# A change to a kernel

A Trainium2 kernel in raw Bass. Each change is traced through the code before it is run; then its result is given, and at the end why.

## The inputs

From the reference program:

~~~python
kernel_name = 'mk_audio_tower_d2_tok_audfeat256_r4_90d58b'
~~~

The reference program's inputs, by name, type and shape:

~~~text
x: float32 [64, 375, 64]
L0_tok_W_in: float32 [2, 64, 64]
L0_tok_b_in: float32 [2, 64]
L0_tok_W_out: float32 [2, 64, 64]
L0_tok_b_out: float32 [2, 64]
L0_tok_core_diag: float32 [64]
L0_tok_conv_filter: float32 [15]
L0_attn_w_qkv: float32 [192, 64]
L0_attn_w_proj: float32 [64, 64]
L0_attn_qn_w: float32 [2]
L0_attn_kn_w: float32 [2]
L0_ffn_gate_w: float32 [64, 16]
L0_ffn_gate_b: float32 [16]
L0_ffn_w1: float32 [16, 64, 128]
L0_ffn_b1: float32 [16, 128]
L0_ffn_w2: float32 [16, 128, 64]
L0_ffn_b2: float32 [16, 64]
L0_ffn_gamma: float32 [64]
L0_ffn_beta: float32 [64]
L1_attn_qkv_w: float32 [192, 64]
L1_attn_qkv_b: float32 [192]
L1_attn_q_gamma: float32 [8]
L1_attn_q_beta: float32 [8]
L1_attn_k_gamma: float32 [8]
L1_attn_k_beta: float32 [8]
L1_attn_proj_w: float32 [64, 64]
L1_attn_proj_b: float32 [64]
L1_ffn_attention_mask: float32 [8, 1, 1, 1024]
L1_ffn_wr: float32 [64, 1]
L1_ffn_br: float32 [1]
L1_ffn_w1: float32 [64, 256]
L1_ffn_b1: float32 [256]
L1_ffn_w2: float32 [256, 64]
L1_ffn_b2: float32 [64]
~~~

## The kernel

This version passes the check below. Parts that the changes do not touch are left out, as marked.

~~~python
from contextlib import ExitStack
import concourse.bass as bass
from concourse import mybir
F32 = mybir.dt.float32
BF16 = mybir.dt.bfloat16
I32 = mybir.dt.int32
U32 = mybir.dt.uint32
ALU = mybir.AluOpType
ACT = mybir.ActivationFunctionType
AX_X = mybir.AxisListType.X
P = 128
PAIRS = 32
# ... lines 13 to 15 left out
T = 188
TP = T // 2
S1 = T - P
UNIT = T + S1
H0, HD0 = 32, 2
H1, HD1 = 8, 8
TERMS = 6
ROWS0 = TERMS * HD0 + 3
E, TOPK_E, F_E = 16, 2, 128
KEEP = int(T * 0.3)
ROUNDS = KEEP // 8
# ... lines 27 to 33 left out
class Steps:
    def __init__(self, sem, names):
        self.sem, self.names, self.next = sem, names, 0
        self.index = {n: k for k, n in enumerate(names)}
        assert len(self.index) == len(names)
    def step(self, name):
        assert self.names[self.next % len(self.names)] == name, (name, self.names[self.next % len(self.names)])
        self.next += 1
        return self.sem, 1
    def of(self, name, i):
        return self.sem, i * len(self.names) + (self.index[name] + 1)
# ... lines 45 to 48 left out
PE_FIRST = ["xT", "tok0", "tok1", "tok2", "tok3", "conv", "hn0T", "qk0", "v0"] + [f"zT{f}" for f in range(8)]
ACT_FIRST = ["x0", "x1", "x2", "x2s", "x3", "x4", "h0", "hn0Tc", "qk0c", "qk0s", "v0c", "q1", "k1", "c1", "q2", "k2", "c2", "q3", "k3", "c3"]
ACT_FIRST += [f"zTc{f}" for f in range(8)]
DVE_FIRST = ln_steps("a") + ["hn0"] + newton("b") + ["qr", "qw", "qkp", "self", "negc"]
# ... lines 53 to 73 left out
DVE_TOPK = [x for k in range(CHUNKS) for x in [n for n in DVE_TOPK if n.startswith(f"k{k}r")] + [f"kept{k}"]]
PE_BACK = ([f"{x}{k}" for k in range(CHUNKS) for x in ("pt0_", "pt1_", "pv")]
           + ["y1T", "yn1T", "proj1", "h3T", "route", "ffz0", "ffz1", "ffo", "ffT"])
ACT_BACK = ([f"{x}{k}" for k in range(CHUNKS) for x in ("pc0_", "pc1_")]
# ... lines 78 to 86 stand in the diff
        def sb(name, shape, dt=F32):
            return ctx.enter_context(nc.sbuf_tensor(name, shape, dt))
        def ps(name, shape, dt=F32):
# ... lines 90 to 148 left out
        hn0 = sb("hn0", [TP, 4, D])
        hn1 = sb("hn1", [TP, 4, D])
        hn2 = sb("hn2", [TP, 4, D])
        hn0T = sb("hn0T", [P, T])
# ... lines 153 to 171 left out
        vp0 = [sb(f"vp0{m}", [P, 2, 1048]) for m in range(2)]
# ... lines 173 to 201 left out
        pt = [sb("pt0", [P, T + D + P]), sb("pt1", [S1, T + D + P])]
# ... lines 203 to 235 left out
        ps_x = ps("ps_x", [P, 512])
        ps_y = ps("ps_y", [P, 512])
        ps_u = ps("ps_u", [P, 512])
        ps_v = ps("ps_v", [P, 512])
        def bank(n):
            return ps_s[n // 2][:, n % 2, :]
# ... lines 242 to 258 left out
        pe_a = Steps(sem("pe_first"), PE_FIRST)
        act_a = Steps(sem("act_first"), ACT_FIRST)
# ... lines 261 to 288 left out
        def _(sp):
            sp.wait_ge(zeroed, 1)
            def load(dst, src):
                sp.dma_start(dst, src).then_inc(loaded, 16)
# ... lines 293 to 337 left out
            def load_x(i):
                before(sp, pe_a, "xT", i)
# ... lines 340 to 384 left out
        def _(pe):
            pe.wait_ge(loaded, n_loads)
            pe.wait_ge(const_pool, 1)
            for n, nat in enumerate((nat0, nat1)):
                for t in range(2):
                    pe.transpose(ps_x[:, 192 * n + 96 * t:192 * n + 96 * t + 96],
                                 nat[:, t].rearrange("r u c -> r (u c)"), ident[0:96, 0:96])
            for n in range(2):
                last = pe.transpose(ps_x[:, 384 + D * n:384 + D * n + D],
# ... lines 394 to 398 left out
            def first_xT(i):
                pe.wait_ge(x_loaded, 32 * i + 32)
                for j in range(3):
                    last = pe.transpose(ps_x[:, XT * j:XT * j + XT], x_in[:, j].rearrange("p u c -> p (u c)"),
                                        ident[0:XT, 0:XT])
                last.then_inc(*pe_a.step("xT"))
            def first_dense(i, n):
                name, rhs = (("x0", x0), ("x1", x1), ("x2s", x2s))[n]
                pe.wait_ge(*act_a.of(name, i))
                pe.matmul(ps_x[:, 0:T_IN], tok_w[:, n, :], rhs, start=True, stop=True).then_inc(*pe_a.step(f"tok{n}"))
            def first_tok3(i):
                pe.wait_ge(*act_a.of("x3", i))
                for j in range(3):
                    o = ps_x[0:XT, P * j:P * j + P]
                    pe.matmul(o, x3[:, XT * j:XT * j + XT], tok_w[:, 3, :], start=True, stop=False)
                    last = pe.matmul(o, ones[:, 0:XT], tok_brow[:].rearrange("a u c -> a (u c)"), start=False, stop=True)
                last.then_inc(*pe_a.step("tok3"))
            def first_conv(i):
                pe.wait_ge(*act_a.of("x4", i))
                for t in range(2):
                    for j in range(2):
                        last = pe.matmul(ps_x[0:TP, P * t:P * t + P], toeplitz[:, t + j, TP * t:TP * t + TP],
                                         x4[:, t + j, :], start=(j == 0), stop=(j == 1))
# ... lines 422 to 439 stand in the diff
                    return
                if e == FIRST_XT:
                    first_xT(i)
                elif e in FIRST_DENSE:
                    first_dense(i, FIRST_DENSE.index(e))
                elif e == FIRST_TOK3:
# ... lines 446 to 458 stand in the diff
                        c = T * j + TP * t
                        last = pe.transpose(o[:, c:c + TP], z[:, 2 * t + u, 4 * half + j, :], ident_b[0:TP, 0:TP])
                last.then_inc(*pe_a.step(f"zT{f}"))
            def attention0(i, done):
                pe.wait_ge(*act_a.of("zTc7", i))
                before(pe, act_s, f"sc{CHUNKS - 1}b", i)
                def scores(n):
# ... lines 466 to 468 left out
                    for b in range(2):
# ... lines 470 to 472 left out
                        for a in range(2):
# ... lines 474 to 476 left out
                            last = pe.matmul(o[0:S1, UNIT * a + T:UNIT * a + UNIT], kT0[rows, u, j, P:T],
                                             qT0[rows, u, j, P:T], start=True, stop=True)
                    last.then_inc(*pe_f.step(f"sc{n}"))
                def values(n):
                    u, m = n // 8, n % 8
                    pe.wait_ge(*pool_f.of(f"sel{n}", i))
                    for c in range(4):
                        w = slice(32 * (4 * m + c), 32 * (4 * m + c) + 32)
                        pe.matmul(ps_y[32 * c:32 * c + 32, T * u:T * u + T], vp0[0][:, u, w], e0[:, n % 2, c, 0:T],
                                  start=(m == 0), stop=False, skip_group_check=True)
                    for c in range(4):
                        w = slice(32 * (4 * m + c), 32 * (4 * m + c) + 32)
                        last = pe.matmul(ps_y[32 * c:32 * c + 32, T * u + P:T * u + T], vp0[1][0:S1, u, w],
                                         e0[0:S1, n % 2, c, T:UNIT], start=False, stop=(m == 7), skip_group_check=True)
                    last.then_inc(*pe_f.step(f"pv{n}"))
                for n in range(18):
# ... lines 493 to 496 left out
                    if done is not None:
                        back(done, n)
            def middle(i, prev):
                before(pe, act_s, "v1c", i)
                pe.wait_ge(*act_f.of("y0c", i))
                to_tokens(y0, ps_x).then_inc(*pe_f.step("y0T"))
                pe.wait_ge(*dve_f.of("yn0", i))
                to_features(yn, ps_x).then_inc(*pe_f.step("yn0T"))
                pe.wait_ge(*act_f.of("yn0Tc", i))
                for t in range(2):
                    last = pe.matmul(ps_x[0:TP, P * t:P * t + P], ynT[:, TP * t:TP * t + TP],
# ... lines 508 to 513 left out
                to_features64(hn1, ps_x).then_inc(*pe_f.step("hn1T"))
                pe.wait_ge(*act_f.of("hn1Tc", i))
                for n in range(4):
                    t, u = n // 2, n % 2
                    o = ps_x[0:TP, E * n:E * n + E]
# ... lines 519 to 523 left out
                o = ps_x[:].bitcast(BF16)
# ... lines 525 to 530 left out
            def experts(i, after):
                def up(e):
                    if e >= 2:
                        pe.wait_ge(*act_f.of(f"gc{e - 2}", i))
                    pe.matmul(bank(e % 2)[:, 0:2 * T], w1e[:, e, :], hn1T[:], start=True, stop=True)
                    pe.matmul(bank(2 + e % 2)[:, 0:2 * T], pick[:, e, :], gT[:], start=True, stop=True)\
                      .then_inc(*pe_f.step(f"z{e}"))
                def down(e):
                    if e == 0:
                        for s in range(3):
                            pe.matmul(ps_y[0:D, 0:2 * T], b2e[:, s, :], gT[:], start=(s == 0), stop=False,
                                      skip_group_check=True)
                    pe.wait_ge(*pool_f.of(f"hp{e}", i))
                    r = D * (e % 2)
                    pe.matmul(ps_y[r:r + D, 0:2 * T], w2e[:, e, :], hp[:, e % 2, :], start=(e == 1), stop=(e >= E - 2),
                              skip_group_check=True).then_inc(*pe_f.step(f"o{e}"))
                for e in range(E + 2):
                    if e < E:
                        up(e)
                    if e >= 2:
                        down(e - 2)
                    first(after, e)
            def rest(i, prev, after):
                if after is not None:
                    pe.wait_ge(*act_a.of("h0", after))
# ... lines 556 to 568 stand in the diff
                for t in range(2):
                    o = ps_x[0:TP, 256 * t:256 * t + 256]
                    last = pe.matmul(o, hn2T[:, TP * t:TP * t + TP], w_qkv1[:, 0:2].rearrange("p k u c -> p (k u c)"),
                                     start=True, stop=True)
# ... lines 573 to 578 stand in the diff
                        pe.wait_ge(*pool_f.of("gq1", i))
                        pe.wait_ge(*act_f.of("kqTc0", i))
                    for a in range(2):
                        for t in range(2):
                            if f < 4:
                                u, p = f // 2, 2 * (f % 2) + a
                                src = zk1[:, 2 * t + u, P * p:P * p + P]
                            else:
                                u = a
                                src = zq1[:, 2 * t + u].rearrange("p n c -> p (n c)")
                            c = T * a + TP * t
                            last = pe.transpose(bank(f % 4)[:, c:c + TP], src, ident[0:TP, 0:TP])
                    last.then_inc(*pe_f.step(f"kqT{f}"))
                pe.wait_ge(*act_f.of("kqTc4", i))
            def to_features(src, dst):
                for t in range(2):
                    last = pe.transpose(dst[:, TP * t:TP * t + TP], src[:, 2 * t:2 * t + 2].rearrange("p u c -> p (u c)"),
                                        ident[0:TP, 0:TP])
                return last
            def to_features64(src, dst):
                for n in range(4):
                    t, u = n // 2, n % 2
                    last = pe.transpose(dst[0:D, T * u + TP * t:T * u + TP * t + TP], src[:, n, :], ident[0:TP, 0:TP])
                return last
            def to_tokens(src, dst):
                for n in range(4):
                    t, u = n // 2, n % 2
                    last = pe.transpose(dst[0:TP, P * n:P * n + P], src[:, T * u + TP * t:T * u + TP * t + TP], ident[:])
# ... lines 607 to 619 left out
            def values1(i, k):
                if i is None:
# ... lines 622 to 628 left out
                for m, (m0, m1) in enumerate(((0, P), (P, T))):
# ... lines 630 to 632 left out
                    pe.transpose(ps_u[0:m1 - m0, T - D:T + D], e_s[:, k, 2, m0:m1], ident[:])
                    pe.transpose(ps_u[0:m1 - m0, 0:P], e_s[:, k, 0, m0:m1], ident[:])
                    last = pe.transpose(ps_u[0:m1 - m0, T + D:T + D + P], e_s[:, k, 1, m0:m1], ident[:])
                    last.then_inc(*pe_b.step(f"pt{m}_{k}"))
                pe.wait_ge(*act_b.of(f"pc1_{k}", i))
                for a in range(2):
                    h = 2 * p + a
                    g, j = h % 4, h // 4
                    pieces = ((T + D, 0, P), (T + D - S1, P, T)) if a else ((0, 0, T),)
                    for m, rows in enumerate((P, S1)):
# ... lines 643 to 647 left out
            def v1(i):
                pe.wait_ge(*dve_f.of("qk1b", i))
                w_v, b_v = (w[:, 2].rearrange("p u c -> p (u c)") for w in (w_qkv1, brow1))
                for o, c, n in ((ps_x[:, 0:P], slice(0, P), P), (ps_x[0:S1, P:2 * P], slice(P, T), S1)):
                    pe.matmul(o, hn2T[:, c], w_v, start=True, stop=False)
                    last = pe.matmul(o, ones[:, 0:n], b_v, start=False, stop=True)
                last.then_inc(*pe_s.step("v1"))
            def back_y1T(i):
                pe.wait_ge(*act_b.of("y1c", i))
                to_tokens(y1, ps_u).then_inc(*pe_b.step("y1T"))
            def back_yn1T(i):
                pe.wait_ge(*dve_b.of("yn1", i))
                to_features(yn1, ps_u).then_inc(*pe_b.step("yn1T"))
            def back_proj1(i):
                pe.wait_ge(*act_b.of("yn1Tc", i))
                for t in range(2):
                    o = ps_u[0:TP, P * t:P * t + P]
# ... lines 665 to 667 left out
            def back_h3T(i):
                pe.wait_ge(*dve_b.of("hn3", i))
                apart(pe, turns_pe)
                to_features64(hn3, ps_u).then_inc(*pe_b.step("h3T"))
            def back_route(i):
                pe.wait_ge(*act_b.of("h3Tc", i))
                apart(pe, turns_pe)
                pe.matmul(ps_u[0:1, 0:2 * T], wr[:], h3T[:], start=True, stop=True).then_inc(*pe_b.step("route"))
            def back_ffz(i, h):
                if h:
                    pe.wait_ge(*act_b.of("routec", i))
                pe.matmul((ps_v, ps_u)[h][:, 0:2 * T], fw1[:, h, :], h3T[:], start=True, stop=True)\
# ... lines 680 to 687 left out
            def back_ffT(i):
                pe.wait_ge(*act_b.of("ffoc", i))
                for t in range(2):
                    last = pe.transpose(ps_u[0:TP, P * t:P * t + P], ffo[:, TP * t:TP * t + TP], ident[:])
                last.then_inc(*pe_b.step("ffT"))
            def back(i, n):
                if n == BACK_Y1T:
                    back_y1T(i)
                elif n == BACK_YN1T:
                    back_yn1T(i)
                elif n == BACK_PROJ1:
                    back_proj1(i)
                elif n == BACK_H3T:
                    back_h3T(i)
                elif n == BACK_ROUTE:
                    back_route(i)
                    back_ffz(i, 0)
                elif n == BACK_FFZ1:
                    back_ffz(i, 1)
                elif n == BACK_FFO:
                    back_ffo(i)
                elif n == BACK_FFT:
                    back_ffT(i)
            def body(i, prev, done, after):
                attention0(i, done)
                middle(i, prev)
                experts(i, after)
                rest(i, prev, after)
                for k in range(CHUNKS):
                    if k == 2:
                        values1(prev, 6)
# ... lines 719 to 735 stand in the diff
            body(1, 0, None, 2)
            with pe.Fori(2, PAIRS - 1) as i:
                body(i, i - 1, i - 2, i + 1)
# ... lines 739 to 746 left out
            for t in range(2):
                last = pe.transpose(ps_x[0:TP, B * t:B * t + B], tail_s[:, TP * t:TP * t + TP], ident[0:B, 0:B])
            last.then_inc(tail_pe, 1)
        @block.scalar
        def _(act):
            act.wait_ge(const_pe, 1)
            for n, w in enumerate((w_qkv0, w_qkv1)):
                for u in range(2):
                    half = slice(D * u, D * u + D)
                    kinds = 2 + n
                    act.copy(w[half, 0:kinds, u, :], ps_x[half, 192 * n:192 * n + D * kinds].rearrange("p (k c) -> p k c", k=kinds))
            for u in range(2):
                half = slice(D * u, D * u + D)
                for a in range(2):
                    for gq in range(2):
                        act.copy(w_qkv0[half, 2, u, :].rearrange("p (jp gh b a d) -> p a gh jp b d", gh=2, b=2, a=2, d=2)[:, a, gq],
                                 ps_x[half, 128:192].rearrange("p (jp a gh b d) -> p a gh jp b d", a=2, gh=2, b=2, d=2)[:, a, gq])
            for u in range(2):
                half = slice(D * u, D * u + D)
                last = act.copy(w_proj[half, :, u, :], ps_x[half, 384:512].rearrange("p (k c) -> p k c", k=2))
# ... lines 767 to 770 left out
            def v_copy(tiles, psum, u, step, j, d):
                for m, rows in enumerate((P, S1)):
                    src = psum[0:rows, P * m + D * u:P * m + D * u + D].rearrange("p (j g d) -> p j g d", j=j, g=4)
                    last = act.copy(v_view(tiles[m], u, step, rows, 0, d), src)
                return last
            def first_dense(i, n):
                if n == 0:
                    act.wait_ge(*pe_a.of("xT", i))
                    act.copy(x0, ps_x[:, 0:T_IN]).then_inc(*act_a.step("x0"))
                elif n == 1:
                    act.wait_ge(*pe_a.of("tok0", i))
                    act.activation(x1, ps_x[:, 0:T_IN], ACT.Tanh, bias=tok_b[:, 0:1]).then_inc(*act_a.step("x1"))
                elif n == 2:
                    act.wait_ge(*pe_a.of("tok1", i))
                    act.activation(x2[:], ps_x[:, 0:T_IN], ACT.Tanh, bias=tok_b[:, 1:2]).then_inc(*act_a.step("x2"))
                    act.wait_ge(*act_a.of("x2", i))
                    act.activation(x2s, x2[:], ACT.Square).then_inc(*act_a.step("x2s"))
                else:
                    act.wait_ge(*pe_a.of("tok2", i))
                    act.activation(x3, ps_x[:, 0:T_IN], ACT.Tanh, bias=tok_b[:, 2:3]).then_inc(*act_a.step("x3"))
            def first_x4(i):
                act.wait_ge(*pe_a.of("tok3", i))
                act.activation(x4[:].rearrange("p j c -> p (j c)"), ps_x[0:XT, 0:3 * P], ACT.Tanh).then_inc(*act_a.step("x4"))
            def first_h0(i):
                act.wait_ge(*pe_a.of("conv", i))
                before(act, dve_f, "h1", i)
# ... lines 797 to 812 stand in the diff
                    return
                if e == FIRST_XT:
                    first_dense(i, 0)
                elif e in FIRST_DENSE:
                    first_dense(i, 1 + FIRST_DENSE.index(e))
                elif e == FIRST_TOK3:
# ... lines 819 to 824 stand in the diff
                return x.rearrange("p (h d) -> p h d", d=2).unsqueeze(2).broadcast_to([TP, P, n, 2])
            def rows0(i, f):
# ... lines 827 to 833 stand in the diff
                if r == 0:
                    qn, kn = (qk0[:, s].rearrange("p t c -> p (t c)") for s in range(2))
                    act.wait_ge(*dve_a.of("negc", i))
                    before(act, pe_a, "zT7", i)
                    act.copy(slots(zq, 0, 3, 1), wide(qn, 3)).then_inc(*act_a.step("q1"))
                    act.copy(slots(zk, 2, 5, 1), wide(kn, 3)).then_inc(*act_a.step("k1"))
                    act.copy(zq[:, :, 12], negc[:]).then_inc(*act_a.step("c1"))
                elif r == 1:
                    act.wait_ge(*pool_a.of("rc1", i))
                    act.copy(slots(zq, 3, 6, 2), wide(res[:, 0, 0], 2)).then_inc(*act_a.step("q2"))
                    act.copy(slots(zk, 1, 6, 4), wide(res[:, 0, 1], 2)).then_inc(*act_a.step("k2"))
                    act.copy(zq[:, :, 13], resc[:, 0]).then_inc(*act_a.step("c2"))
                else:
                    act.wait_ge(*pool_a.of("rc2", i))
                    act.copy(slots(zq, 4, 5, 1), wide(res[:, 1, 0], 1)).then_inc(*act_a.step("q3"))
                    act.copy(slots(zk, 0, 1, 1), wide(res[:, 1, 1], 1)).then_inc(*act_a.step("k3"))
                    act.copy(zq[:, :, 14], resc[:, 1]).then_inc(*act_a.step("c3"))
            def attention0(i, prev, done):
                for n in range(18):
                    if n < 16:
# ... lines 854 to 856 left out
                        src = ps_s[n % 2][:, :, 0:2 * UNIT].rearrange("p b (a c) -> p b a c", a=2)
                        dst = e0[:, n % 2].rearrange("p (b a) c -> p b a c", b=2)
                        act.activation(dst[:, :, :, 0:T], src[:, :, :, 0:T], ACT.Exp)
                        act.activation(dst[0:S1, :, :, T:UNIT], src[0:S1, :, :, T:UNIT], ACT.Exp).then_inc(*act_f.step(f"ex{n}"))
                    if prev is not None and n + 2 < CHUNKS:
                        exps1(prev, n + 2)
                    if done is not None:
                        back(done, n)
            def middle(i, prev):
                act.wait_ge(*pe_f.of("pv15", i))
                act.copy(y0[:], ps_y[:, 0:2 * T]).then_inc(*act_f.step("y0c"))
                act.wait_ge(*pe_f.of("yn0T", i))
                act.copy(ynT[:], ps_x[:, 0:T]).then_inc(*act_f.step("yn0Tc"))
# ... lines 870 to 872 left out
                act.copy(hn1T[:], ps_x[0:D, 0:2 * T]).then_inc(*act_f.step("hn1Tc"))
# ... lines 874 to 877 left out
                act.copy(gT[:], ps_x[:].bitcast(BF16)[0:3 * E, 0:2 * T]).then_inc(*act_f.step("gTc"))
            def experts(i, after):
                for e in range(E):
                    act.wait_ge(*pe_f.of(f"z{e}", i))
                    if e >= 2:
                        act.wait_ge(*pool_f.of(f"hp{e - 2}", i))
                    act.activation(hr[:, e % 2, :], bank(e % 2)[:, 0:2 * T], ACT.Relu, bias=b1e[:, e:e + 1])\
                       .then_inc(*act_f.step(f"relu{e}"))
                    act.copy(hg[:, e % 2, :], bank(2 + e % 2)[:, 0:2 * T]).then_inc(*act_f.step(f"gc{e}"))
                    first(after, e)
# ... lines 888 to 904 stand in the diff
                    dst = kT1[:, f // 2, 2 * (f % 2):2 * (f % 2) + 2, :] if f < 4 else qT1[:]
                    act.copy(dst.rearrange("p a t -> p (a t)"), bank(f % 4)[:, 0:2 * T]).then_inc(*act_f.step(f"kqTc{f}"))
            def scores1(i, k):
                before(act, dve_t, f"kept{k}", i)
                act.wait_ge(*pe_s.of(f"s{k}", i))
                act.copy(w_s[:, k, 0:2, :], ps_s[k % 2][:, :, 0:T]).then_inc(*act_s.step(f"sc{k}a"))
                for a in range(2):
                    half = slice(D * a, D * a + D)
                    last = act.copy(w_s[half, k, 2, :], ps_s[k % 2][half, a, T:2 * T])
# ... lines 914 to 920 left out
            def values1(i, k):
                if i is None:
                    return
                for m, rows in enumerate((P, S1)):
                    act.wait_ge(*pe_b.of(f"pt{m}_{k}", i))
                    act.copy(pt[m][:], ps_u[0:rows, 0:T + D + P]).then_inc(*act_b.step(f"pc{m}_{k}"))
            def v1(i):
                act.wait_ge(*pe_s.of("v1", i))
                before(act, pe_b, f"pv{CHUNKS - 1}", i)
                for u in range(2):
                    last = v_copy(vp1, ps_x, u, 137, 2, HD1)
                last.then_inc(*act_s.step("v1c"))
            def back_y1(i):
                act.wait_ge(*pe_b.of(f"pv{CHUNKS - 1}", i))
                act.copy(y1[:], ps_v[:, 0:2 * T]).then_inc(*act_b.step("y1c"))
            def back_yn1T(i):
                act.wait_ge(*pe_b.of("yn1T", i))
                act.copy(yn1T[:], ps_u[:, 0:T]).then_inc(*act_b.step("yn1Tc"))
            def back_h3T(i):
                act.wait_ge(*pe_b.of("h3T", i))
                act.copy(h3T[:], ps_u[0:D, 0:2 * T]).then_inc(*act_b.step("h3Tc"))
            def back_route(i):
# ... lines 943 to 945 left out
                act.activation(rw[:], ps_u[0:1, 0:2 * T], ACT.Identity, bias=br[:, 0:1]).then_inc(*act_b.step("routec"))
            def back_gelu(i):
                for h in range(2):
                    act.wait_ge(*pe_b.of(f"ffz{h}", i))
                    act.activation(gh[:, h, :], (ps_v, ps_u)[h][:, 0:2 * T], ACT.Gelu_apprx_tanh, bias=fb1[:, h:h + 1])\
# ... lines 951 to 954 left out
            def back_ffT(i):
# ... lines 956 to 958 left out
                act.copy(ffy[:].rearrange("p n c -> p (n c)"), ps_u[0:TP, 0:256]).then_inc(*act_b.step("ffTc"))
            def back(i, n):
                if n == BACK_Y1T:
                    back_y1(i)
                elif n == BACK_YN1T:
                    back_yn1T(i)
                elif n == BACK_H3T:
                    back_h3T(i)
                elif n == BACK_ROUTE:
                    back_route(i)
                elif n == BACK_FFZ1:
                    back_gelu(i)
                elif n == BACK_FFO:
                    back_ffo(i)
                elif n == BACK_FFT:
                    back_ffT(i)
            def body(i, prev, done, after):
                attention0(i, prev, done)
                middle(i, prev)
                experts(i, after)
                rest(i, prev, after)
                for k in range(CHUNKS):
                    if k == 2:
                        values1(prev, 6)
                    if k == 6:
                        values1(prev, 7)
# ... lines 985 to 1002 stand in the diff
                rows0(0, f)
            body(0, None, None, 1)
            body(1, 0, None, 2)
# ... lines 1006 to 1017 left out
        def _(pool):
# ... lines 1019 to 1042 left out
            def squares(i):
                pool.wait_ge(*act_a.of("qk0s", i))
                sq2 = qk0s[:].rearrange("p k t (h d) -> p (k t h) d", d=2)
                pool.tensor_tensor(rx[:], sq2[:, :, 0], sq2[:, :, 1], ALU.add).then_inc(*pool_a.step("ss"))
                pool.wait_ge(*pool_a.of("ss", i))
                apart(pool, turns_pool)
                pool.tensor_scalar(rx[:], rx[:], 1.0 / HD0, 1e-6, ALU.mult, ALU.add).then_inc(*pool_a.step("sx"))
# ... lines 1050 to 1052 left out
            def first_parts(i):
                pool.wait_ge(*act_a.of("c1", i))
                pool.tensor_tensor(r4[0][0], q4[0], slot(zq, 0), ALU.subtract).then_inc(*pool_a.step("rq1"))
                pool.tensor_tensor(r4[0][1], q4[1], slot(zk, 2), ALU.subtract).then_inc(*pool_a.step("rk1"))
                pool.tensor_tensor(resc[:, 0], negc[:], zq[:, :, 12], ALU.subtract).then_inc(*pool_a.step("rc1"))
            def second_parts(i):
                pool.wait_ge(*act_a.of("c2", i))
# ... lines 1060 to 1066 stand in the diff
                for e in range(E):
                    pool.wait_ge(*act_f.of(f"gc{e}", i))
# ... lines 1069 to 1074 stand in the diff
                pool.tensor_tensor(flat(sq1), flat(c1), flat(c1), ALU.mult).then_inc(*pool_f.step("g_sq"))
                pool.wait_ge(*dve_f.of("g_gam", i))
                for n in range(2):
                    dst = zq1[:, :, n, :].rearrange("p (t u) c -> p t u c", t=2)
                    pool.tensor_tensor(dst, c1[:, 0].rearrange("p (t u) c -> p t u c", t=2),
                                       bet1[:, 0].rearrange("p (u c) -> p u c", u=2).unsqueeze(1).broadcast_to([TP, 2, 2, D]),
                                       ALU.add).then_inc(*pool_f.step(f"gq{n}"))
# ... lines 1082 to 1087 left out
            def causal(i, units):
                for n in units:
# ... lines 1090 to 1093 left out
                    late = e0[0:S1, n % 2, :, T:UNIT]
                    pool.affine_select(late, late, [[0, 4], [1, S1]], ALU.is_ge, 0.0, base=0, channel_multiplier=-1)\
                        .then_inc(*pool_f.step(f"sel{n}"))
            def body(i, prev, after):
# ... lines 1098 to 1110 stand in the diff
            body(0, None, 1)
            body(1, 0, 2)
            with pool.Fori(2, PAIRS - 1) as i:
# ... lines 1114 to 1117 left out
        def _(dve):
# ... lines 1119 to 1123 left out
            for m in range(2):
                const(dve.memset(vp0[m][:], 0.0))
# ... lines 1126 to 1130 left out
            for m in range(2):
                for u in range(2):
                    const(dve.memset(v_view(vp0[m], u, 131, P, HD0, HD0 + 1), 1.0))
# ... lines 1134 to 1141 left out
            for s in range(2):
                const(dve.tensor_scalar(rms_w[:, s, :].rearrange("p (h d) -> p h d", d=2),
                                        rms_raw[:, s, :].unsqueeze(1).broadcast_to([TP, D, 2]),
                                        HD0 ** -0.5 if s == 0 else 1.0, None, ALU.mult))
# ... lines 1146 to 1150 left out
            const(dve.tensor_scalar(room[:], room[:], float(HD0), -SHIFT_ROOM, ALU.mult, ALU.add))
            for s in range(2):
                for dst, n in ((gam1, s), (bet1, 2 + s)):
                    const(dve.tensor_scalar(dst[:, s, :].rearrange("p (h d) -> p h d", d=HD1),
# ... lines 1155 to 1186 left out
            def centre(src, tag, i, steps):
                dve.tensor_reduce(lnt[:, 0, :], src[:], AX_X, ALU.add).then_inc(*steps.step(f"{tag}_sum"))
                dve.wait_ge(*steps.of(f"{tag}_sum", i))
                dve.scalar_tensor_tensor(cen[:], over(lnt[:, 0, :]), -1.0 / D, src[:], ALU.mult, ALU.add)\
# ... lines 1191 to 1201 left out
            def norm_tok(i):
                dve.wait_ge(*act_a.of("h0", i))
                centre(h0, "a", i, dve_a)
                dve.tensor_tensor(hn0[:], cen[:], over(lnt[:, 4, :]), ALU.mult).then_inc(*dve_a.step("hn0"))
            def roots0(i):
                dve.wait_ge(*pool_a.of("sx", i))
                rsqrt(rx[:], rr[:], rt[:], "b", i, dve_a)
# ... lines 1209 to 1279 left out
            def mixed(i):
                dve.wait_ge(*pe_f.of("moeT", i))
                v = ps_x[0:TP, :].rearrange("p (n a c) -> p n a c", n=4, a=2)
                dve.tensor_tensor(my[:], hn1[:], v[:, :, 0, :], ALU.add).then_inc(*dve_f.step("ma"))
                dve.wait_ge(*dve_f.of("ma", i))
                dve.tensor_tensor(my[:], my[:], v[:, :, 1, :], ALU.add).then_inc(*dve_f.step("mb"))
                dve.wait_ge(*dve_f.of("mb", i))
                centre(my[:], "d", i, dve_f)
                dve.tensor_tensor(mn[:], cen[:], over(lnt[:, 4, :]), ALU.mult).then_inc(*dve_f.step("dn"))
                dve.wait_ge(*dve_f.of("dn", i))
                gamma = ln_gb[:, 0, :].unsqueeze(1).broadcast_to([TP, 4, D])
                dve.tensor_tensor(mn[:], mn[:], gamma, ALU.mult).then_inc(*dve_f.step("dg"))
                dve.wait_ge(*dve_f.of("dg", i))
                dve.wait_ge(*pool_f.of("h1b", i))
                before(dve, pool_k, "h2k", i)
                dve.tensor_tensor(h2[:], mn[:], h1[:], ALU.add).then_inc(*dve_f.step("h2"))
                dve.wait_ge(*dve_f.of("h2", i))
                centre(h2, "f", i, dve_f)
                dve.tensor_tensor(hn2[:], cen[:], over(lnt[:, 4, :]), ALU.mult).then_inc(*dve_f.step("hn2"))
            def norm_heads(i, prev):
                dve.wait_ge(*pe_f.of("qk1", i))
                for t in range(2):
                    dve.tensor_tensor(qk1[:, :, 2 * t:2 * t + 2, :],
                                      ps_x[0:TP, 256 * t:256 * t + 256].rearrange("p (k u c) -> p k u c", k=2, u=2),
                                      bqk1[:].unsqueeze(2).broadcast_to([TP, 2, 2, D]), ALU.add).then_inc(*dve_f.step(("qk1a", "qk1b")[t]))
                dve.wait_ge(*dve_f.of("qk1b", i))
                groups = lambda t: t.rearrange("p k n (h d) -> p (k n h) d", d=HD1)
                dve.tensor_reduce(n1[:, 0, :], groups(qk1[:]), AX_X, ALU.add).then_inc(*dve_f.step("g_sum"))
                dve.wait_ge(*dve_f.of("g_sum", i))
                dve.scalar_tensor_tensor(groups(c1), over(n1[:, 0, :], HD1), -1.0 / HD1, groups(qk1[:]), ALU.mult, ALU.add)\
                   .then_inc(*dve_f.step("g_cen"))
                topk(prev, 6, 3, 4)
                dve.wait_ge(*pool_f.of("g_sq", i))
                dve.tensor_reduce(n1[:, 2, :], groups(sq1), AX_X, ALU.add).then_inc(*dve_f.step("g_ssq"))
                dve.wait_ge(*dve_f.of("g_ssq", i))
                dve.tensor_scalar(n1[:, 3, :], n1[:, 2, :], 1.0 / HD1, 1e-5, ALU.mult, ALU.add).then_inc(*dve_f.step("g_var"))
                dve.wait_ge(*dve_f.of("g_var", i))
                rsqrt(n1[:, 3, :], n1[:, 4, :], n1[:, 5, :], "g", i, dve_f)
                dve.tensor_tensor(groups(c1), groups(c1), over(n1[:, 4, :], HD1), ALU.mult).then_inc(*dve_f.step("g_norm"))
                dve.wait_ge(*dve_f.of("g_norm", i))
                c4 = c1.rearrange("p k (t u) c -> p k t (u c)", t=2)
                dve.tensor_tensor(c4, c4, gam1[:].unsqueeze(2).broadcast_to([TP, 2, 2, P]), ALU.mult).then_inc(*dve_f.step("g_gam"))
                dve.wait_ge(*dve_f.of("g_gam", i))
                for t in range(2):
                    dst = zk1[:, 2 * t:2 * t + 2, :].rearrange("p u (h x) -> p u h x", x=72)[:, :, :, 0:HD1]
                    dve.tensor_tensor(dst, c1[:, 1, 2 * t:2 * t + 2].rearrange("p u (h d) -> p u h d", d=HD1),
                                      bet1[:, 1].rearrange("p (u h d) -> p u h d", u=2, d=HD1), ALU.add)\
                       .then_inc(*dve_f.step(f"gk{t}"))
# ... lines 1328 to 1334 left out
            def topk(i, k, first=0, last=ROUNDS):
                if i is None:
                    return
                if first == 0:
                    dve.wait_ge(*act_s.of(f"e{k}", i))
                for r in range(first, last):
                    if r:
                        for t in range(3):
                            dve.wait_ge(*dve_t.of(f"k{k}r{r - 1}r{t}", i))
                            apart(dve, turns_dve)
                            dve.max(m8[:, k, t, :], w_s[:, k, t, :]).then_inc(*dve_t.step(f"k{k}r{r}m{t}"))
                    for t in range(3):
                        if r:
                            dve.wait_ge(*dve_t.of(f"k{k}r{r}m{t}", i))
                        apart(dve, turns_dve)
                        dve.match_replace(w_s[:, k, t, :], m8[:, k, t, :], w_s[:, k, t, :], NEG)\
                           .then_inc(*dve_t.step(f"k{k}r{r}r{t}"))
                if last < ROUNDS:
                    return
                dve.wait_ge(*dve_t.of(f"k{k}r{ROUNDS - 1}r2", i))
                dve.scalar_tensor_tensor(e_s[:, k], w_s[:, k], NEG_TEST, e_s[:, k], ALU.is_lt, ALU.mult)\
                   .then_inc(*dve_t.step(f"kept{k}"))
            def back_attended(i):
                dve.wait_ge(*pe_b.of("y1T", i))
                heads_out(ps_u, rec1, yn1, 2, HD1, dve_b, ("rec1", "yn1"), i)
            def back_norm(i):
                dve.wait_ge(*pe_b.of("proj1", i))
                dve.wait_ge(*pool_k.of("h2k", i))
                dve.tensor_tensor(h3[:].rearrange("p n c -> p (n c)"), ps_u[0:TP, 0:256], h2k[:].rearrange("p n c -> p (n c)"),
# ... lines 1364 to 1371 left out
            def body(i, prev, done, after):
                topk(prev, 1, 0, 4)
                if done is not None:
                    back_attended(done)
                topk(prev, 1, 4)
                topk(prev, 2, 0, 4)
                if done is not None:
                    back_norm(done)
                topk(prev, 2, 4)
                topk(prev, 3)
                attended(i, prev)
# ... lines 1383 to 1396 stand in the diff
                first_max(i, 1)
                topk(prev, 7)
                for k in range(2, 6):
                    first_max(i, k)
                topk(i, 0, 0, R0[0])
                first_max(i, 6)
                topk(i, 0, R0[0], R0[1])
                first_max(i, 7)
                topk(i, 0, R0[1])
            R0 = (2, 4)
            norm_tok(0)
            roots0(0)
# ... lines 1409 to 1416 left out
            for k in range(1, CHUNKS):
                topk(PAIRS - 1, k)
# ... lines 1419 to 1448 left out
            tail(dve.tensor_copy(wt.rearrange("p t b -> p (t b)"), ps_x[0:TP, 0:2 * B]))
# ... lines 1450 to 1481 left out
~~~

## The check

Each version is built for the chip and then run in the instruction-level simulator with its race detector on. The run must end, and the outputs must be finite and agree with the reference within bounds. A version can fail by a data race, a semaphore race, a deadlock, NaN or inf, wrong values, a read of memory that it has not written, or a refusal by the build. The simulator fills memory that was never written with NaN and refuses most reads of bytes that still belong to an earlier tile.

## Change 1, to the kernel above

~~~diff
--- before.py
+++ after.py
@@ -78,9 +78,8 @@
             + ["y1c", "yn1Tc", "h3Tc", "routec", "gelu0", "gelu1", "ffoc", "ffTc"])
 DVE_BACK = ["rec1", "yn1", "h3"] + ln_steps("r") + ["hn3", "hsum"]
 POOL_KEEP = ["h2k"]
-FIRST_XT, FIRST_DENSE, FIRST_TOK3, FIRST_CONV = 0, (2, 4, 6), 8, 10
-PARTS_AT = (0, 2)
-ROWS_AT = 4
+FIRST_XT, FIRST_DENSE, FIRST_TOK3, FIRST_CONV, FIRST_HN0T, FIRST_QK0, FIRST_V0 = 0, (1, 2, 3), 4, 5, 12, 13, 15
+FIRST_SQUARES = 14
 BACK_Y1T, BACK_YN1T, BACK_PROJ1, BACK_H3T, BACK_ROUTE, BACK_FFZ1, BACK_FFO, BACK_FFT = 0, 4, 5, 12, 13, 14, 15, 16
 def audio_tower(nc, dram, out, route_dram, h_dram, y_dram):
     with ExitStack() as ctx:
@@ -422,18 +421,18 @@
                 last.then_inc(*pe_a.step("conv"))
             def first_hn0T(i):
                 pe.wait_ge(*dve_a.of("hn0", i))
-                to_features(hn0, ps_y).then_inc(*pe_a.step("hn0T"))
+                to_features(hn0, ps_u).then_inc(*pe_a.step("hn0T"))
             def first_qk0(i):
                 pe.wait_ge(*act_a.of("hn0Tc", i))
                 for t in range(2):
-                    last = pe.matmul(ps_y[0:TP, 256 * t:256 * t + 256], hn0T[:, TP * t:TP * t + TP],
+                    last = pe.matmul(ps_u[0:TP, 256 * t:256 * t + 256], hn0T[:, TP * t:TP * t + TP],
                                      w_qkv0[:, 0:2].rearrange("p k u c -> p (k u c)"), start=True, stop=True)
                 last.then_inc(*pe_a.step("qk0"))
             def first_v0(i):
                 pe.wait_ge(*act_a.of("qk0s", i))
                 w_v = w_qkv0[:, 2].rearrange("p u c -> p (u c)")
-                pe.matmul(ps_y[:, 0:P], hn0T[:, 0:P], w_v, start=True, stop=True)
-                pe.matmul(ps_y[0:S1, P:2 * P], hn0T[:, P:T], w_v, start=True, stop=True)\
+                pe.matmul(ps_u[:, 0:P], hn0T[:, 0:P], w_v, start=True, stop=True)
+                pe.matmul(ps_u[0:S1, P:2 * P], hn0T[:, P:T], w_v, start=True, stop=True)\
                   .then_inc(*pe_a.step("v0"))
             def first(i, e):
                 if i is None:
@@ -446,13 +445,19 @@
                     first_tok3(i)
                 elif e == FIRST_CONV:
                     first_conv(i)
+                elif e == FIRST_HN0T:
+                    first_hn0T(i)
+                elif e == FIRST_QK0:
+                    first_qk0(i)
+                elif e == FIRST_V0:
+                    first_v0(i)
             def rows0(i, f):
                 side, u, half = f // 4, f // 2 % 2, f % 2
                 if f == 0:
                     pe.wait_ge(*act_a.of("c3", i))
-                if f >= 2:
-                    pe.wait_ge(*act_a.of(f"zTc{f - 2}", i))
-                o = (ps_x, ps_y)[f % 2][:].bitcast(BF16)
+                if f >= 4:
+                    pe.wait_ge(*act_a.of(f"zTc{f - 4}", i))
+                o = bank(f % 4).bitcast(BF16)
                 z = (zq, zk)[side][:].rearrange("p (n j y) r -> p n j (y r)", n=4, y=4)
                 for j in range(4):
                     for t in range(2):
@@ -556,13 +561,9 @@
                 pe.wait_ge(*act_f.of("moec", i))
                 to_tokens(moe, ps_x).then_inc(*pe_f.step("moeT"))
                 if after is not None:
-                    first_hn0T(after)
+                    pe.wait_ge(*act_a.of("v0c", after))
                 values1(prev, 3)
-                if after is not None:
-                    first_qk0(after)
                 values1(prev, 4)
-                if after is not None:
-                    first_v0(after)
                 pe.wait_ge(*dve_f.of("hn2", i))
                 to_features(hn2, ps_x).then_inc(*pe_f.step("hn2T"))
                 pe.wait_ge(*act_f.of("hn2Tc", i))
@@ -573,6 +574,10 @@
                 last.then_inc(*pe_f.step("qk1"))
                 values1(prev, 5)
                 pe.wait_ge(*act_f.of(f"gc{E - 1}", i))
+                if after is not None:
+                    for f in range(8):
+                        rows0(after, f)
+                    pe.wait_ge(*act_a.of("zTc7", after))
                 pe.wait_ge(*dve_f.of("gk1", i))
                 for f in range(5):
                     if f == 4:
@@ -719,17 +724,9 @@
                     if k == 6:
                         values1(prev, 7)
                     scores1(i, k)
-                    if after is not None and k >= ROWS_AT:
-                        rows0(after, 2 * (k - ROWS_AT))
-                        rows0(after, 2 * (k - ROWS_AT) + 1)
-                if after is not None:
-                    pe.wait_ge(*act_a.of("zTc6", after))
                 v1(i)
             for e in range(E):
                 first(0, e)
-            first_hn0T(0)
-            first_qk0(0)
-            first_v0(0)
             for f in range(8):
                 rows0(0, f)
             body(0, None, None, 1)
@@ -797,16 +794,16 @@
                 act.copy(h0[:].rearrange("p n c -> p (n c)"), ps_x[0:TP, 0:256]).then_inc(*act_a.step("h0"))
             def first_hn0T(i):
                 act.wait_ge(*pe_a.of("hn0T", i))
-                act.copy(hn0T[:], ps_y[:, 0:T]).then_inc(*act_a.step("hn0Tc"))
+                act.copy(hn0T[:], ps_u[:, 0:T]).then_inc(*act_a.step("hn0Tc"))
             def first_qk0(i):
                 act.wait_ge(*pe_a.of("qk0", i))
-                src = ps_y[0:TP, :].rearrange("p (t k c) -> p k t c", t=2, k=2)
+                src = ps_u[0:TP, :].rearrange("p (t k c) -> p k t c", t=2, k=2)
                 act.copy(qk0[:], src).then_inc(*act_a.step("qk0c"))
                 act.activation(qk0s[:], src, ACT.Square).then_inc(*act_a.step("qk0s"))
             def first_v0(i):
                 act.wait_ge(*pe_a.of("v0", i))
                 for u in range(2):
-                    last = v_copy(vp0, ps_y, u, 131, 8, HD0)
+                    last = v_copy(vp0, ps_u, u, 131, 8, HD0)
                 last.then_inc(*act_a.step("v0c"))
             def first(i, e):
                 if i is None:
@@ -819,6 +816,12 @@
                     first_x4(i)
                 elif e == FIRST_CONV:
                     first_h0(i)
+                elif e == FIRST_HN0T:
+                    first_hn0T(i)
+                elif e == FIRST_QK0:
+                    first_qk0(i)
+                elif e == FIRST_V0:
+                    first_v0(i)
             def slots(z, a, b, s):
                 return z[:, :, 0:12].rearrange("p h (s d) -> p h s d", d=2)[:, :, a:b:s, :]
             def wide(x, n):
@@ -827,7 +830,7 @@
                 side, u, half = f // 4, f // 2 % 2, f % 2
                 act.wait_ge(*pe_a.of(f"zT{f}", i))
                 dst = (qT0, kT0)[side][:, u, 4 * half:4 * half + 4, :].rearrange("p j t -> p (j t)")
-                act.copy(dst, (ps_x, ps_y)[f % 2][:].bitcast(BF16)[:, 0:4 * T]).then_inc(*act_a.step(f"zTc{f}"))
+                act.copy(dst, bank(f % 4).bitcast(BF16)[:, 0:4 * T]).then_inc(*act_a.step(f"zTc{f}"))
             def parts0(i, r):
                 if i is None:
                     return
@@ -888,17 +891,16 @@
             def rest(i, prev, after):
                 act.wait_ge(*pe_f.of(f"o{E - 1}", i))
                 act.copy(moe[:], ps_y[:, 0:2 * T]).then_inc(*act_f.step("moec"))
-                if after is not None:
-                    first_hn0T(after)
+                parts0(after, 0)
                 values1(prev, 3)
-                if after is not None:
-                    first_qk0(after)
+                parts0(after, 1)
                 values1(prev, 4)
-                if after is not None:
-                    first_v0(after)
                 act.wait_ge(*pe_f.of("hn2T", i))
                 act.copy(hn2T[:], ps_x[:, 0:T]).then_inc(*act_f.step("hn2Tc"))
-                parts0(after, 0)
+                parts0(after, 2)
+                if after is not None:
+                    for f in range(8):
+                        rows0(after, f)
                 values1(prev, 5)
                 for f in range(5):
                     act.wait_ge(*pe_f.of(f"kqT{f}", i))
@@ -985,18 +987,10 @@
                     scores1(i, k)
                     if k == EXP_AT:
                         exps1(i, 0)
-                    if k in PARTS_AT:
-                        parts0(after, 1 + PARTS_AT.index(k))
-                    if after is not None and k >= ROWS_AT:
-                        rows0(after, 2 * (k - ROWS_AT))
-                        rows0(after, 2 * (k - ROWS_AT) + 1)
                 exps1(i, 1)
                 v1(i)
             for e in range(E):
                 first(0, e)
-            first_hn0T(0)
-            first_qk0(0)
-            first_v0(0)
             for r in range(3):
                 parts0(0, r)
             for f in range(8):
@@ -1060,7 +1054,7 @@
                 pool.tensor_tensor(r4[1][0], r4[0][0], slot(zq, 3), ALU.subtract).then_inc(*pool_a.step("rq2"))
                 pool.tensor_tensor(r4[1][1], r4[0][1], slot(zk, 1), ALU.subtract).then_inc(*pool_a.step("rk2"))
                 pool.tensor_tensor(resc[:, 1], resc[:, 0], zq[:, :, 13], ALU.subtract).then_inc(*pool_a.step("rc2"))
-            def experts(i):
+            def experts(i, after):
                 pool.wait_ge(*dve_f.of("c_cen", i))
                 pool.tensor_tensor(h1[:], h1[:], ln_gb[:, 1, :].unsqueeze(1).broadcast_to([TP, 4, D]), ALU.add)\
                     .then_inc(*pool_f.step("h1b"))
@@ -1069,6 +1063,8 @@
                     if e >= 2:
                         pool.wait_ge(*pe_f.of(f"o{e - 2}", i))
                     pool.tensor_tensor(hp[:, e % 2, :], hr[:, e % 2, :], hg[:, e % 2, :], ALU.mult).then_inc(*pool_f.step(f"hp{e}"))
+                    if e == FIRST_SQUARES and after is not None:
+                        squares(after)
             def norm_heads(i):
                 flat = lambda t: t.rearrange("p k n c -> p (k n c)")
                 pool.wait_ge(*dve_f.of("g_cen", i))
@@ -1098,13 +1094,11 @@
                 causal(i, range(16))
                 if prev is not None:
                     keep(prev)
-                experts(i)
-                if after is not None:
-                    squares(after)
-                norm_heads(i)
+                experts(i, after)
                 if after is not None:
                     first_parts(after)
                     second_parts(after)
+                norm_heads(i)
             squares(0)
             first_parts(0)
             second_parts(0)
@@ -1383,14 +1377,15 @@
                 topk(prev, 4, 1, 3)
                 gates(i)
                 topk(prev, 4, 3)
-                topk(prev, 5)
-                topk(prev, 6, 0, 3)
+                topk(prev, 5, 0, 4)
                 if after is not None:
                     norm_tok(after)
-                mixed(i)
+                topk(prev, 5, 4)
                 if after is not None:
                     roots0(after)
                     scaled0(after)
+                mixed(i)
+                topk(prev, 6, 0, 3)
                 norm_heads(i, prev)
                 topk(prev, 6, 4)
                 first_max(i, 0)
~~~

### Trace

1. The hunks, in order.
 - Constants: the FIRST_* slots are renumbered (conv at 5, hn0T 12, qk0 13, v0 15). FIRST_SQUARES = 14 is new. PARTS_AT and ROWS_AT go.
 - PE first_hn0T / first_qk0 / first_v0: bank ps_y becomes ps_u.
 - PE first: dispatches those three inside the experts loop.
 - PE rows0: output goes to bank(f % 4) of ps_s, and the reuse wait becomes zTc{f-4}.
 - PE rest: the three calls go and a wait on v0c(after) comes. After values1(prev, 5) and the gc15 wait, eight rows0 and a zTc7 wait come.
 - PE body: rows0 leaves the chunk loop, and the zTc6 wait before v1 goes. The PE prologue loses three calls.
 - ACT first_*: reads ps_u. ACT first dispatches. ACT rows0 reads bank(f % 4).
 - ACT rest: parts0(0), (1), (2) and eight rows0 come in. ACT body and prologue lose the matching calls.
 - Pool: squares(after) sits at e = 14 of experts. first_parts and second_parts come before norm_heads.
 - DVE body: topk 5 is split around norm_tok, roots0 and scaled0 precede mixed, and topk(prev, 6, 0, 3) follows mixed.

2. Step-name order. `Steps.step` asserts the listed order.
 - PE_FIRST: hn0T (12), qk0 (13), v0 (15), then zT0..7. This holds.
 - ACT_FIRST: hn0Tc, qk0c, qk0s, v0c, then q1..c3, then zTc0..7. This holds.
 - DVE_FIRST: hn0 comes from norm_tok, and roots0 and scaled0 follow.
 - DVE_TOPK: chunk 5 finishes before chunk 6 starts, and rounds 0–2, 3, 4.. of chunk 6 stay in order.
 - pool_a and pool_f are separate counters. ss and sx still precede rq1.
 No assert is tripped by the printed lines.

3. Does moving the dense part into experts block any queue? The trip for after = 2 in body(1, 0, None, 2) goes as follows.
 - PE e=12: up(12) needs gc10, down(10) needs hp10, and first_hn0T needs hn0(2).
 - DVE reaches norm_tok after gates(1), topk(0, 4) and topk(0, 5, 0, 4). It then needs h0(2), which ACT emits at e = 5.
 - ACT e=12 waits for hn0T and emits hn0Tc. PE e=13 emits qk0, and ACT e=13 emits qk0c and qk0s.
 - Pool e=14 emits hp14 after gc14 and o12, then waits for qk0s(2), already issued at ACT e=13.
 - PE e=15: up(15) needs gc13, down(13) needs hp13, and first_v0 needs qk0s. ACT e=15 copies v0c.
 Every wait points to something earlier in the other queue, so experts drains.

4. Is ps_u free at e = 12? Each PE values1 contains `pe.wait_ge(*act_b.of(f"pc1_{k}", i))` after its last transpose. Any values1 call issued before experts has therefore had ps_u copied out already. The calls presumably in the middle part are in left-out lines. Afterwards hn0Tc and qk0s order the three uses among themselves, and `pe.wait_ge(*act_a.of("v0c", after))` stands before `values1(prev, 3)`. The bank is handed over cleanly on both sides that are printed.

5. Banks of ps_s for rows0. experts writes bank(e % 2) and bank(2 + e % 2). PE waits for gc15 before rows0, and ACT emits relu15 before gc15, so all four banks have been read. For f = 4..7 the wait on zTc{f-4} covers reuse. zTc7 stands before kqT0, which takes bank 0 again. In bf16 a bank holds 1024 elements and 4 * T = 752 are used. The prologue case is covered by `pe.wait_ge(*act_a.of("zTc7", i))` in attention0. Data hazards here are closed.

6. Overwritten SBUF. vp0 is rewritten at e = 15 of pair i. Its readers, the pv matmuls of pair i, ended before ACT's `act.wait_ge(*pe_f.of("pv15", i))`. qT0 and kT0 are rewritten after zT{f}, which PE issues after all of attention0; the Trainium skill's tensor-engine page says matmuls complete in program order. Both are ordered.

7. DVE and Pool around rest. roots0(after) needs sx from Pool at e = 14, which needs nothing from mixed. negc follows from scaled0. ACT parts0(0) then emits c1, Pool first_parts emits rc1, ACT parts0(1) emits c2, and Pool second_parts emits rc2. Pool no longer has norm_heads in front of these, so g_cen is not required for them. mixed still needs moeT, issued by PE before its v0c wait. This chain flows.

8. Does PE rest agree with ACT rest in order? With prev = 0 and after = 2 (body 1), the two queues read:
 - PE: moeT, wait v0c, values1(0, 3), values1(0, 4), hn2T, wait hn2Tc, qk1, **values1(0, 5)**, wait gc15, **rows0(2, 0..7)**, wait zTc7.
 - ACT: moec, parts0(2, 0), values1(0, 3), parts0(2, 1), values1(0, 4), hn2Tc, parts0(2, 2), **rows0(2, 0..7)**, **values1(0, 5)**.
 The last two items are swapped.

9. Does the swap block?
 - ACT's first rows0 executes `act.wait_ge(*pe_a.of(f"zT{f}", i))` with f = 0, i = 2. zT0(2) is incremented only by PE rows0(2, 0), which lies after PE values1(0, 5).
 - PE values1(0, 5) executes `pe.wait_ge(*act_b.of(f"pc1_{k}", i))` with k = 5, i = 0, before its pv matmuls. pc1_5 is incremented only by ACT values1(0, 5), which lies after ACT rows0(2, 0..7).
 PE waits for ACT and ACT waits for PE.

10. Can some other increment meet either wait?
 - `of` gives i * len + index + 1, an absolute count. For pair 0 in ACT_BACK the value is the position of pc1_5. ACT has then done pc0_0 to pc1_4 at most, and done is None in body 1, so no back step has raised act_b. The count is short by two: pc0_5 and pc1_5.
 - For pe_a, pair 2 has stepped through v0 and no further; zT0 is the next name.
 - Queue order is fixed for each engine, so neither can skip ahead.
 The cycle is closed on every schedule.

11. Does body(0, None, None, 1) already reach it? There prev is None, and values1 returns at `if i is None: return` on both engines, so body 0 passes. Body 1 is the first with both prev and after set, and the loop bodies repeat the pattern.

12. Weighing. The names, banks and SBUF reuse close on printed lines, and the ps_u hand-over on both sides that are printed. The one fault found is the opposite order of values1(prev, 5) and rows0(after, ·) on PE and ACT. It is certain and needs no unlucky timing. No race or wrong value was found that would come earlier. The forecast is that the run stops in body 1, with PE held on pc1_5 and ACT held on zT0.

Verdict before the run: it deadlocks (chance of passing: 3 in 100).

### Result

The version deadlocked.

~~~text
DeadlockException: Deadlock detected!
simulate(): machine quiescent with 17 timeline(s) still parked — deadlock:
  core 0 I-12547: parked on SemWait { wait: SyncWait { sync_type: semaphore, id: 131, ant_name: Some("act_back"), wait_mode: sem_ge_reg, wait_value: None, wait_reg: Some("SP_tmp_158") }, receive_overhead_ns: 0 }
  core 0 I-1464: parked on SemWait { wait: SyncWait { sync_type: semaphore, id: 131, ant_name: Some("act_back"), wait_mode: sem_ge_imm, wait_value: Some(11), wait_reg: None }, receive_overhead_ns: 12 }
  core 0 I-4098: parked on SemWait { wait: SyncWait { sync_type: semaphore, id: 118, ant_name: Some("pe_first"), wait_mode: sem_ge_imm, wait_value: Some(44), wait_reg: None }, receive_overhead_ns: 8 }
[cut]
~~~

## Trying a fix

Steps 8 to 10 found it. `pe_first` 44 is 2 * 17 + 10, zT0 of pair 2, ACT's wait. `act_back` 11 is pc0_5 of pair 0, likely PE's wait before pt1_5 in a left-out line, one earlier than step 10's pc1_5. The message is cut. ACT must take PE's order.

~~~diff
--- before.py
+++ after.py
@@ -899,8 +899,8 @@
                 act.copy(hn2T[:], ps_x[:, 0:T]).then_inc(*act_f.step("hn2Tc"))
                 parts0(after, 2)
+                values1(prev, 5)
                 if after is not None:
                     for f in range(8):
                         rows0(after, f)
-                values1(prev, 5)
                 for f in range(5):
                     act.wait_ge(*pe_f.of(f"kqT{f}", i))
~~~

ACT now serves pt0_5 and pt1_5 before it waits for zT0, as PE issues them. kept5 needs nothing from either queue's later items, and c3 is stepped before values1(prev, 5), so PE's rows0 can start. Step counts are unchanged. The remaining risk is SBUF views declared in left-out lines, such as c1 and sq1, which might share bytes with the parts that Pool now handles earlier. That is unproved, so a pass is more likely than not. Chance of passing: 77 in 100.

The patched version passed the check.

The run confirms that giving ACT PE's order lets the kernel finish and agree with the reference; the patched version was not run on a chip. The patch cures the fault. It gives up only ACT's `rows0` copies ahead of its `values1(prev, 5)`. Moving PE's `values1(prev, 5)` behind its `zTc7` wait would also align the queues. PE's wait before `pt1_5` remains a guess at left-out lines. The feared overlap of SBUF views caused no failure here.

## Why change 1 failed

The rule comes from the code: a name's increment must not stand behind a wait that needs it. Before the change, both engines called `rows0` after `scores1(i, k)` for `k >= ROWS_AT`, behind `values1(prev, 5)`. A chip would hang too: the Trainium skill's hang-debugging page lists unsatisfiable semaphore waits as a cause, and in the queue orders of the failing version neither wait can pass.

The trace in hindsight. Steps 8 and 9 decided it.

Step 12 is false in "PE held on pc1_5": the wait shown is for `pc0_5`, and PE likely stops on a line left out of the print. ACT on `zT0` is right. Step 10's shortfall of two, from 10 to 12, is right for `pc1_5`.

The counts in the failing run's message, pair 2 for `pe_first` and pair 0 for `act_back`, fit body 1, as step 11 has it. The patched version's pass agrees with the bank and buffer closings of steps 4 to 6, without testing any of them alone. Step 4 rests partly on left-out lines, and so does step 7's claim that negc follows from `scaled0`.

To carry over. When blocks that hand data between two in-order queues are moved, write both queues' new sequences side by side for the first trip where every optional block is active, and check that no wait stands, in its own queue, ahead of an increment that the other queue needs before it can meet that wait. Two blocks may change their relative order where no cycle of waits arises, through these two queues or any other engine's, the step names keep their listed order and the data hazards stay closed.
